# A change to a kernel

A Trainium2 kernel in raw Bass. Each change is traced through the code before it is run; then its result is given, and at the end why.

## The inputs

From the reference program:

~~~python
kernel_name = 'mk_decoder_postln_d1_seqx_r4_95dfd9'
~~~

The reference program's inputs, by name, type and shape:

~~~text
x: float32 [16, 256, 512]
ctx_2048: float32 [16, 256, 512]
L0_attn_Wq: float32 [512, 512]
L0_attn_Wk: float32 [512, 512]
L0_attn_Wv: float32 [512, 512]
L0_attn_Wo: float32 [512, 512]
L0_attn_bo: float32 [512]
L0_attn_lq1: float32 [16]
L0_attn_lq2: float32 [16]
L0_attn_lk1: float32 [16]
L0_attn_lk2: float32 [16]
L0_xattn_decay: float32 [1, 16, 1]
L0_ffn_W_fc: float32 [2048, 512]
L0_ffn_W_proj: float32 [512, 2048]
~~~

## The kernel

This version passes the check below. Parts that the changes do not touch are left out, as marked.

~~~python
from contextlib import ExitStack
import concourse.bass as bass
from concourse import mybir
import numpy as np
F32 = mybir.dt.float32
F32R = mybir.dt.float32r
BF16 = mybir.dt.bfloat16
I32 = mybir.dt.int32
ALU = mybir.AluOpType
ACT = mybir.ActivationFunctionType
AX = mybir.AxisListType.X
P = 128
B, S, D = 16, 256, 512
T = B * S
SB = 512
NSB = T // SB
TT = SB // P
KC = D // P
H = 16
HD = D // H
QD = HD // 2
LANES = P // H
G = SB // LANES
# ... lines 24 to 30 left out
QSCALE = float(QD) ** -0.5
# ... lines 32 to 36 left out
def at(i, per, k):
    return i * per + k
def later(i):
    return not (isinstance(i, int) and i == 0)
# ... lines 41 to 48 left out
def program(nc, x_in, ctx_in, wq, wk, wv, wo, bo, lq1, lq2, lk1, lk2, decay, w_fc, w_proj, out):
    x_t = x_in.rearrange("b s d -> (b s) d").rearrange("(i t p) d -> i p t d", i=NSB, p=P)
# ... lines 51 to 54 left out
    q_scr = nc.dram_tensor("q_scr", [NSB, LANES, D, G], F32, kind="Internal").ap()
    k_scr = nc.dram_tensor("k_scr", [NSB, LANES, D, G], F32, kind="Internal").ap()
    v_scr = nc.dram_tensor("v_scr", [NSB, LANES, D, G], F32, kind="Internal").ap()
    d_scr = nc.dram_tensor("d_scr", [P, H * G], F32, kind="Internal").ap()
    o_scr = nc.dram_tensor("o_scr", [NSB, LANES, D, G], F32, kind="Internal").ap()
# ... lines 60 to 62 left out
    with ExitStack() as stack:
        def sem(name):
            return stack.enter_context(nc.semaphore(name))
# ... lines 66 to 84 left out
        row_max = sb("s", "row_max", [P, 2, G // 2], F32)
        row_sum = sb("s", "row_sum", [P, 2, G // 2], F32)
        row_inv = sb("s", "row_inv", [P, 2, G // 2], F32)
        o_ms = sb("s", "o_ms", [P, G], F32)
        o_rs = sb("s", "o_rs", [P, G], F32)
        nt1 = sb("s", "nt1", [P, G], F32)
        nt2 = sb("s", "nt2", [P, G], F32)
# ... lines 92 to 112 left out
        qbd = sb("y", "qbd", [P, LANES, H, G], F32)
        dbd = sb("z", "dbd", [P, LANES, H, G], F32)
        k2 = sb("c", "k2", [P, 2 * H, G], F32)
        v2 = sb("c", "v2", [P, HD, G], F32)
        sc = sb("c", "sc", [P, 2, G // 2, 2 * H], F32)
        p1 = sb("c", "p1", [P, H, G], F32)
        p2 = sb("c", "p2", [P, H, G // 2], F32)
        diff = sb("c", "diff", [P, H, G], F32)
        o_sb = sb("c", "o_sb", [P, HD, G], F32)
        o_sq = sb("c", "o_sq", [P, 2, SB], F32)
# ... lines 123 to 131 left out
        xb = sb("x", "xb", [P, TT, D], F32)
# ... lines 133 to 148 left out
        ps_f = stack.enter_context(nc.psum_tensor("ps_f", [P, 2, 512], F32))
        ps_s = stack.enter_context(nc.psum_tensor("ps_s", [P, 4, 512], F32))
        ps_o = stack.enter_context(nc.psum_tensor("ps_o", [P, 512], F32))
        ps_t = stack.enter_context(nc.psum_tensor("ps_t", [P, 512], F32))
# ... lines 153 to 168 left out
        s_neg, s_y, s_max, s_cap = sem("s_neg"), sem("s_y"), sem("s_max"), sem("s_cap")
# ... lines 170 to 172 left out
        av_cp, av_sq = sem("av_cp"), sem("av_sq")
# ... lines 174 to 185 left out
        ot_ld, xb_ld, cx_ld = sem("ot_ld"), sem("xb_ld"), sem("cx_ld")
        ot_hi, ot_lo = sem("ot_hi"), sem("ot_lo")
        xb_bias = sem("xb_bias")
        cx_ps, cx_sq = sem("cx_ps"), sem("cx_sq")
        scanned = sem("scanned")
        rs_ps = sem("rs_ps")
        op_ps = sem("op_ps")
        y_done, y_st = sem("y_done"), sem("y_st")
# ... lines 194 to 196 left out
        x2_done = sem("x2_done")
        x2_cp = sem("x2_cp")
        xx_ps, xx_hi, xx_lo = sem("xx_ps"), sem("xx_hi"), sem("xx_lo")
# ... lines 200 to 215 left out
            return w[:, m, k, :] if m < 3 else wo_st[:, part, k, :]
        def rsqrt(step, y, x, t1, t2):
            step(nc.vector.tensor_scalar(y.bitcast(I32), x.bitcast(I32), -0.5, RSQRT_MAGIC, ALU.mult, ALU.add))
            for _ in range(3):
                step(nc.vector.tensor_tensor(t1, y, y, ALU.mult))
                step(nc.vector.scalar_tensor_tensor(out=t2, in0=t1, scalar=-0.5, in1=x, op0=ALU.mult, op1=ALU.mult))
                step(nc.vector.scalar_tensor_tensor(out=y, in0=t2, scalar=1.5, in1=y, op0=ALU.add, op1=ALU.mult))
        CUTS_2 = [0, 5, 10, 15, 20, 29, 33, 37, 42, 46, 51, 55, 60, 64]
        CUTS_1 = [0, 0, 0, 7, 13, 20, 26, 33, 39, 46, 52, 58, 64]
# ... lines 225 to 236 stand in the diff
            for i in range(3):
                body(i, i >= 2, i >= 1, False)
            with eng.Fori(3, NSB) as i:
                body(i, True, True, True)
        LAG = 3
        AT_CTX = [2, 3, 4, 5]
        AT_PROJ = [4, 5, 6, 7]
        AT_SCAN = [9, 10, 11, 12]
        def phase_b(eng, body):
# ... lines 246 to 251 left out
        def _(sp):
            for m, w in enumerate((wq, wk, wv, wo)):
                sp.dma_start(w_raw[:, m, :, :], w.rearrange("(c p) d -> p c d", p=P)).then_inc(wraw_ld[m], 16)
                if m == 1:
                    sp.dma_start(xa[:], x_t[0]).then_inc(xa_ld, 16)
            for n, l in enumerate((lq1, lk1, lq2, lk2)):
                sp.dma_start(lvec[:, n, :], l.rearrange("(a n) -> a n", a=1).to_broadcast([P, QD])).then_inc(lam_ld, 16)
            dec_v = decay.rearrange("a (k q) c -> q (a c) k", q=4)
            for q in range(4):
                sp.dma_start(dec[32 * q:32 * (q + 1), :], dec_v[q].to_broadcast([32, KC]),
                             allow_slow_non_contiguous=True).then_inc(dec_ld, 16)
            for part in range(2):
                sp.wait_ge(wtr_hi, 16)
                sp.wait_ge(wtr_lo, 16)
                sp.dma_start(wo_scr[part], wo_st[:, part, :, :].bitcast(F32)).then_inc(wo_wr, 16)
            def hold(*waits):
                for n, (signal, value) in enumerate(waits):
                    if n and not isinstance(value, int):
                        sp.sem_inc(passed, 1)
                    sp.wait_ge(signal, value)
            def f_written(i, chunks):
                return [(f_wr[n % 3], at(i, 64, 16 * (n // 3 + 1))) for n in chunks]
            def q_load(i, s):
                for t in range(LANES):
                    sp.dma_start(qbd[H * t:H * (t + 1), t, :, :],
                                 q_scr[i, t, s * 256:(s + 1) * 256, :].rearrange("(d a) g -> d a g", a=H)
                                 ).then_inc(qbd_ld, 16)
            def k2_load(i):
                sp.dma_start(k2[:], k_scr[i].rearrange("t (d h) g -> (t d) h g", h=2 * H)).then_inc(k2_ld, 16)
            def v2_load(i):
                hold(*([(av_ps, at(i, 4, 0))] if later(i) else []),
                     *f_written(i, (9, 10, 11)))
                sp.dma_start(v2[:], v_scr[i].rearrange("t (h e) g -> (t h) e g", e=HD)).then_inc(v2_ld, 16)
            def first_half_load(i):
                hold((s_ps, at(i, 4, 0)) if later(i) else (zeroed, 2), *f_written(i, (0, 1, 5, 6, 7)))
                k2_load(i)
                q_load(i, 0)
            def second_half_load(i):
                hold((s_ps, at(i, 4, 2)), *f_written(i, (2, 3)))
                q_load(i, 1)
            def diff_write(i):
                hold((s_diff, at(i, 2, 2)))
                sp.dma_start(d_scr, diff[:].rearrange("p h g -> p (h g)")).then_inc(d_wr, 16)
            def dbd_load(i):
                hold((d_wr, at(i, 16, 16)))
                for t in range(LANES):
                    sp.dma_start(dbd[H * t:H * (t + 1), t, :, :],
                                 d_scr[H * t:H * (t + 1), :].rearrange("a (h g) -> h a g", g=G)
                                 ).then_inc(dbd_ld, 16)
            def o_write(i):
                hold((o_done, i + 1))
                sp.dma_start(o_scr[i].rearrange("t (a e) g -> (t a) e g", e=HD), o_sb[:]).then_inc(o_wr, 16)
            def w2_write(i):
                for r in range(2):
                    hold((wt_ev, at(i, 4, r + 3)))
                    sp.dma_start(w2_scr[:, bass.ds(i * 2 + r, 1), :],
                                 w_st[:, r:r + 1, :]).then_inc(wt_wr[r], 16)
            def body(i, do_2, do_1, do_o, last=False):
                if do_2:
                    v2_load(i - 2)
                if not later(i):
                    sp.dma_start(w_in[:].rearrange("p (r d) -> p r d", d=D), fc_t[i]).then_inc(wt_ld, 16)
                if not last:
                    hold((xt_ps, at(i, 4, 4)))
                    sp.dma_start(xa[:], x_t[i + 1]).then_inc(xa_ld, 16)
                if do_1:
                    first_half_load(i - 1)
                if later(i):
                    hold((wt_ps, at(i, 4, 0)))
                    sp.dma_start(w_in[:].rearrange("p (r d) -> p r d", d=D), fc_t[i]).then_inc(wt_ld, 16)
# ... lines 322 to 329 left out
                hold((wt_ps, at(i, 4, 2)))
                sp.dma_start(w_in[:].rearrange("p (b n) -> p b n", b=4), proj_t[i]).then_inc(wt_ld, 16)
                for r in range(2):
                    hold((wt_ev, at(i, 4, r + 1)))
                    sp.dma_start(w1_scr[:, :, bass.ds(i * 256 + r * P, P)],
# ... lines 335 to 337 left out
            with sp.Fori(3, NSB - 1) as i:
                body(i, True, True, True)
            body(NSB - 1, True, True, True, last=True)
            def ot_load(i):
                for c in range(KC):
                    sp.dma_start(ot[:, c, :].rearrange("p (t g) -> p t g", g=G),
                                 o_scr[i, :, c * P:(c + 1) * P, :].rearrange("t p g -> p t g")).then_inc(ot_ld, 16)
            def load_first(i):
                sp.dma_start(cx[:], ctx_t[i]).then_inc(cx_ld, 16)
                ot_load(i)
            hold((f_ps, at(NSB, 12, 0)), (wo_wr, 32), (o_wr, 16))
            load_first(0)
            sp.dma_start(woh[:].bitcast(F32), wo_scr[0]).then_inc(wo_ld, 16)
            sp.dma_start(wol[:].bitcast(F32), wo_scr[1]).then_inc(wo_ld, 16)
            w2_write(NSB - 1)
            hold(*f_written(NSB - 1, (9, 10, 11)), *((w, at(NSB, 32, 0)) for w in wt_wr))
            sp.dma_start(bob[:], bo.rearrange("(a n) -> a n", a=1).to_broadcast([P, D])).then_inc(bo_ld, 16)
            sp.dma_start(xb[:], x_t[0]).then_inc(xb_ld, 16)
            v2_load(NSB - 2)
            o_write(NSB - 3)
            first_half_load(NSB - 1)
# ... lines 359 to 364 stand in the diff
            hold((s_ps, at(NSB, 4, 0)))
            for half in (slice(0, 2), slice(2, 4)):
# ... lines 367 to 376 stand in the diff
            o_write(NSB - 1)
            def body_b(i, prep, fin):
                if fin:
                    hold((o2_done, at(i, TT, 0)))
                    sp.dma_start(out_t[i - 1], res[:]).then_inc(out_wr, 16)
                if prep:
                    hold((ot_hi, i + 2), (ot_lo, i + 2), (cx_ps, at(i, TT, 2 * TT)))
                    load_first(i + 2)
                    hold((x2_done, at(i, TT, 2 * TT)))
                    sp.dma_start(xb[:], x_t[i + 2]).then_inc(xb_ld, 16)
            body_b(0, True, False)
            with sp.Fori(1, NSB - 2) as i:
# ... lines 389 to 391 left out
            hold((o2_done, at(NSB, TT, 0)))
            sp.dma_start(out_t[NSB - 1], res[:]).then_inc(out_wr, 16)
            sp.wait_ge(out_wr, 16 * NSB)
        @block.tensor
        def _(pe):
            pe.wait_ge(id_set, 2)
            for n in range(16):
# ... lines 399 to 403 left out
                for c in range(KC):
                    last = nc.tensor.transpose(ps_s[:, n % 4, c * P:(c + 1) * P],
                                               w_raw[:, n // 4, c, (n % 4) * P:(n % 4 + 1) * P], ident[:])
                last.then_inc(wtr_ps, 1)
            pe.wait_ge(wtr_hi, 16)
            pe.wait_ge(wtr_lo, 16)
            def x_transpose(i, t):
                if t == 0:
                    pe.wait_ge(xa_ld, at(i, 16, 16))
                    if later(i):
                        pe.wait_ge(wt_ev, at(i - 1, 4, 2))
                elif t == 1:
                    if later(i):
# ... lines 417 to 420 left out
                for k in range(KC):
                    last = nc.tensor.transpose(x_bank(t)[:, k * P:(k + 1) * P], xa[:, t, k * P:(k + 1) * P], ident[:])
                last.then_inc(xt_ps, 1)
            def project(i, n, beside):
                if n >= 2 or later(i):
# ... lines 426 to 430 left out
                for k in range(KC):
                    for w, xx in ((wh, xth), (wh, xtl), (wl, xth)):
                        last = nc.tensor.matmul(ps_f[:, n % 2, :], w[:, n // 4, k, cols], xx[:, k, :],
                                                start=(k == 0 and xx is xth and w is wh),
                                                stop=(k == KC - 1 and w is wl))
                    if k == KC - 1:
                        last.then_inc(f_ps, 1)
                    beside(k)
            def scores(i, c, first, end):
                if first == 0:
                    if c % 2 == 0:
                        pe.wait_ge(qbd_ld, at(i, 256, 128 * (c // 2 + 1)))
                    if c == 0:
# ... lines 444 to 451 stand in the diff
                for g in range(first, end):
                    gg = (c % 2) * (G // 2) + g
                    last = nc.tensor.matmul(bank[:, g, :], qbd[:, :, :, gg].rearrange("p a b -> p (a b)"),
                                            k2[:, :, gg], start=True, stop=True)
                if end == G // 2:
                    last.then_inc(s_ps, 1)
            def mix(i, c, first, end):
                if first == 0:
                    if c == 0:
                        pe.wait_ge(dbd_ld, at(i, 128, 128))
                        pe.wait_ge(v2_ld, at(i, 16, 16))
                        if isinstance(i, int) and i == NSB - 2:
# ... lines 464 to 479 stand in the diff
                    last.then_inc(av_ps, 1)
            def w_transpose(i, u, r):
                pe.wait_ge(wt_ev, at(i, 4, 2 * u + r))
                if r == 0:
                    tiles = TT if u == 0 or isinstance(i, int) and i == NSB - 1 else 2 * TT
                    pe.wait_ge(xt_hi, at(i, TT, tiles))
                    pe.wait_ge(xt_lo, at(i, TT, tiles))
                pe.wait_ge(wt_qs, at(i, 2, u + 1))
                for k in range(4):
# ... lines 489 to 492 left out
                    last = nc.tensor.transpose(ps_t[:, k * P:(k + 1) * P], src, ident[:])
                last.then_inc(wt_ps, 1)
            def woven_scores(i, half, first, end):
                for c in range(2):
                    a, b = max(first - 32 * c, 0), min(end - 32 * c, 32)
                    if a < b:
                        scores(i, 2 * half + c, a, b)
            def woven_mix(i, first, end):
                mix(i, first // 16, first % 16, (end - 1) % 16 + 1)
            def body(i, do_2, do_1, do_o):
# ... lines 503 to 508 left out
                for n in range(12):
                    def beside(k):
# ... lines 511 to 516 left out
                        if n >= 9 and do_2:
                            part = 4 * (n - 9) + k
                            woven_mix(i - 2, CUTS_M[part], CUTS_M[part + 1])
# ... lines 520 to 522 left out
                    if n in W_SECOND and later(i):
                        w_transpose(i - 1, 1, W_SECOND.index(n))
            phase_a(pe, body)
            def ctx_transpose(i, t):
                if t == 0:
                    pe.wait_ge(cx_ld, at(i, 16, 16))
                    if not later(i):
                        pe.wait_ge(wt_ev, at(NSB, 4, 0))
                    elif not (isinstance(i, int) and i == 1):
                        pe.wait_ge(m_step, at(i - 2, M_STEPS, 1))
                else:
                    pe.wait_ge(cx_sq, at(i, TT, t))
                for k in range(KC):
                    last = nc.tensor.transpose(ps_t[:, k * P:(k + 1) * P], cx[:, t, k * P:(k + 1) * P], ident[:])
                last.then_inc(cx_ps, 1)
            def out_project(i, t, beside=None):
# ... lines 539 to 549 stand in the diff
                    pe.wait_ge(y_done, 1)
                rows = slice(t * P, (t + 1) * P)
                for k in range(KC):
                    for a, w in ((oth, woh), (oth, wol), (otl, woh)):
                        last = nc.tensor.matmul(proj_bank(i, t), a[:, k, rows], w[:, k, :],
                                                start=(k == 0 and w is woh and a is oth),
                                                stop=(k == KC - 1 and a is otl))
                    if k == KC - 1:
                        last.then_inc(op_ps, 1)
                    if beside:
                        beside(k)
            def scan_transpose(i, t):
# ... lines 562 to 566 left out
                for k in range(KC):
                    last = nc.tensor.transpose(ps_t[:, k * P:(k + 1) * P], kv[:, k, t * P:(t + 1) * P], ident[:])
                last.then_inc(rs_ps, 1)
            def x2_transpose(i, t):
                bank = x2_bank(i, t)
                pe.wait_ge(x2_done, at(i, TT, TT))
                if t == 0:
                    pe.wait_ge(z_done, at(i, TT, TT))
                if t == 1:
                    pe.wait_ge(y_done, at(i, TT, TT))
                if t >= 2:
                    pe.wait_ge(xx_hi, at(i, TT, t - 1))
                    pe.wait_ge(xx_lo, at(i, TT, t - 1))
                for k in range(KC):
                    last = nc.tensor.transpose(bank[:, k * P:(k + 1) * P], x2n[:, t, k * P:(k + 1) * P], ident[:])
                last.then_inc(xx_ps, 1)
            def up(i, j):
# ... lines 584 to 589 stand in the diff
                    pe.wait_ge(r_done, at(i, HC, j - 1))
                for k in range(KC):
                    for xx in (x2h, x2l):
                        last = nc.tensor.matmul(ps_f[:, j % 2, :], w1[:, k, j * P:(j + 1) * P], xx[:, k, :],
                                                start=(k == 0 and xx is x2h), stop=(k == KC - 1 and xx is x2l))
                last.then_inc(f1_ps, 1)
            def down(i, j):
                pe.wait_ge(hh_done, at(i, HC, j + 1))
                pe.wait_ge(hl_done, at(i, HC, j + 1))
                if j == 0 and later(i):
                    pe.wait_ge(f2_ev, at(i, TT, 0))
                if not later(i) and j % (HC // 2) == 0:
                    pe.wait_ge(w2_ld[j // (HC // 2)], 16)
                for t in range(TT):
                    for a in (hh, hl):
                        last = nc.tensor.matmul(ps_s[:, t, :], a[:, j % 4, t * P:(t + 1) * P], w2[:, j, :],
                                                start=(j == 0 and a is hh), stop=(j == HC - 1 and a is hl))
                last.then_inc(f2_ps, 1)
            def mean_square(i):
                if not later(i):
                    pe.wait_ge(const_ok, 1)
                pe.wait_ge(ha_done, at(i, HC - 1, HC - 1))
                if isinstance(i, int) and i == NSB - 1:
                    pe.wait_ge(m_step, at(i, M_STEPS, 0))
                for t in range(TT):
                    last = nc.tensor.matmul(ps_t[:, t:t + 1], h_acc[:, t * P:(t + 1) * P], ones[:],
                                            start=True, stop=True)
                last.then_inc(ms_ps, 1)
            for n in range(5):
                scores(NSB - 2, 2, 6 * n, 6 * n + (8 if n == 4 else 6))
# ... lines 620 to 623 left out
            for t in range(2):
                out_project(0, t, lambda k: scores(NSB - 2, 3, 16 * t + 4 * k, 16 * t + 4 * (k + 1)))
            ctx_transpose(0, 3)
            for t in range(2, TT):
                out_project(0, t)
            for c in (0, 1):
                scores(NSB - 1, c, 0, G // 2)
            mix(NSB - 2, 0, 0, G // 4)
            mix(NSB - 2, 1, 0, G // 4)
# ... lines 633 to 647 stand in the diff
                    if j == 0 and fin:
                        mean_square(i - 1)
                    if j >= LAG:
                        down(i, j - LAG)
# ... lines 652 to 658 stand in the diff
                for j in range(HC - LAG, HC):
                    if prep and j < HC - 1:
                        x2_transpose(i + 1, 2 * (j - HC + LAG))
                        x2_transpose(i + 1, 2 * (j - HC + LAG) + 1)
                    down(i, j)
            phase_b(pe, body_b)
            mean_square(NSB - 1)
        @block.scalar
        def _(act):
            for n in range(16):
                act.wait_ge(wtr_ps, n + 1)
                m, k = n // 4, n % 4
                for high, raw in zip(weight_columns(m, weight_part(m, k, wh, 0), True),
                                     weight_columns(m, ps_s[:, k, :], False)):
                    last = nc.scalar.activation(high, raw, ACT.Copy, scale=QSCALE if m == 0 else 1.0)
                last.then_inc(wtr_hi, 1)
            act.wait_ge(lam_step, 2)
            nc.scalar.activation(lexp[:], lsum[:], ACT.Exp).then_inc(lam_exp, 1)
            def x_upper(i, t):
                act.wait_ge(xt_ps, at(i, TT, t + 1))
                if t == 0 and later(i):
# ... lines 680 to 682 left out
            def f_copy(i, n):
                act.wait_ge(f_ps, at(i, 12, n + 1))
                if n >= 3 or later(i):
                    act.wait_ge(f_wr[n % 3], at(i, 64, 16 * (n // 3)))
                nc.scalar.activation(f_sb[:, n % 3, :], ps_f[:, n % 2, :], ACT.Copy).then_inc(f_ev, 1)
                act.wait_ge(f_ev, at(i, 12, n + 1))
                act.dma_start((q_scr, k_scr, v_scr)[n // 4][i, :, (n % 4) * P:(n % 4 + 1) * P, :]
                              .rearrange("t f g -> f t g"),
                              f_sb[:, n % 3, :].rearrange("p (t g) -> p t g", g=G)).then_inc(f_wr[n % 3], 16)
            def exps(i, c):
                act.wait_ge(s_sub, at(i, 4, c + 1))
                nc.scalar.activation(sc[:, c % 2, :, :], sc[:, c % 2, :, :], ACT.Exp).then_inc(s_exp, 1)
            def mixed(i, c):
# ... lines 696 to 706 stand in the diff
                    act.wait_ge(wt_pn, at(i, 2, 1))
                elif later(i):
                    act.wait_ge(wt_pn, at(i, 2, 0))
                nc.scalar.activation(w_b[:], w_in[:], ACT.Copy).then_inc(wt_b, 1)
            def w_copy(i, u, r):
                act.wait_ge(wt_ps, at(i, 4, 2 * u + r + 1))
                if u == 1 or later(i):
                    act.wait_ge(wt_wr[r], at(i, 32, 16 * u))
                nc.scalar.activation(w_st[:, r, :], ps_t[:], ACT.Copy).then_inc(wt_ev, 1)
            def body(i, do_2, do_1, do_o):
                for t in range(TT):
                    x_upper(i, t)
                if do_2:
                    exps(i - 2, 2)
                for n in range(12):
                    if do_2 and n >= 9:
                        mixed(i - 2, n - 9)
                    f_copy(i, n)
                    if do_2 and n == 2:
                        exps(i - 2, 3)
                    if n in W_FIRST:
                        w_copy(i, 0, W_FIRST.index(n))
                    if do_1 and n == 6:
                        exps(i - 1, 0)
# ... lines 731 to 734 left out
                    if do_1 and n == 8:
                        exps(i - 1, 1)
                    if n in W_SECOND and later(i):
                        w_copy(i - 1, 1, W_SECOND.index(n))
                if do_2:
                    mixed(i - 2, 3)
# ... lines 741 to 743 left out
            def out_upper(i):
                act.wait_ge(ot_ld, at(i, 64, 64))
                if later(i):
                    act.wait_ge(op_ps, at(i, TT, 0))
                nc.scalar.activation(oth[:], ot[:], ACT.Copy).then_inc(ot_hi, 1)
            def ctx_square(i, t):
                act.wait_ge(cx_ps, at(i, TT, t + 1))
                if t == 0 and later(i):
                    act.wait_ge(rs_ps, at(i, TT, 0))
                nc.scalar.activation(kv[:, :, t * P:(t + 1) * P], ps_t[:].rearrange("p (k t) -> p k t", k=KC),
                                     ACT.Square).then_inc(cx_sq, 1)
            def x2_upper(i, t):
                act.wait_ge(xx_ps, at(i, TT, t + 1))
                if t == 0 and later(i):
                    act.wait_ge(f1_ps, at(i, HC, 0))
                nc.scalar.activation(x2h[:, :, t * P:(t + 1) * P],
                                     x2_bank(i, t).rearrange("p (k t) -> p k t", k=KC),
                                     ACT.Copy).then_inc(xx_hi, 1)
            def hidden(i, j):
                act.wait_ge(f1_ps, at(i, HC, j + 1))
                if j >= 1 or later(i):
                    act.wait_ge(h_done, at(i, HC, j))
                nc.scalar.activation(r_sb[:], ps_f[:, j % 2, :], ACT.Relu).then_inc(r_done, 1)
                act.wait_ge(r_done, at(i, HC, j + 1))
                if j >= 4 or later(i):
                    act.wait_ge(hh_done, at(i, HC, j - 3))
                    act.wait_ge(hl_done, at(i, HC, j - 3))
                    act.wait_ge(hq_done, at(i, HC, j - 3))
                nc.scalar.activation(h_sb[:, j % 4, :], r_sb[:], ACT.Square).then_inc(h_done, 1)
                act.wait_ge(h_done, at(i, HC, j + 1))
# ... lines 774 to 782 stand in the diff
            exps(NSB - 1, 0)
# ... lines 784 to 804 stand in the diff
                    if j == 6:
                        act.wait_ge(x2_done, at(i, TT, TT))
                        if fin:
                            act.wait_ge(o1_done, at(i, TT, 0))
                        else:
                            act.wait_ge(o_wr, at(NSB, 16, 0))
                        nc.scalar.activation(x2c[:], x2n[:], ACT.Copy).then_inc(x2_cp, 1)
                if prep:
                    for t in range(TT):
# ... lines 814 to 817 left out
                for t in range(TT):
                    nc.scalar.activation(res[:, t, :], ps_s[:, t, :], ACT.Copy).then_inc(f2_ev, 1)
            phase_b(act, body_b)
        @block.vector
        def _(v):
            for n in range(16):
# ... lines 824 to 826 left out
                for low, high, raw in zip(weight_columns(m, weight_part(m, k, wl, 1), True),
                                          weight_columns(m, weight_part(m, k, wh, 0), True),
                                          weight_columns(m, ps_s[:, k, :], False)):
                    last = nc.vector.scalar_tensor_tensor(out=low, in0=raw, scalar=QSCALE if m == 0 else 1.0,
                                                          in1=high.bitcast(F32), op0=ALU.mult, op1=ALU.subtract)
                last.then_inc(wtr_lo, 1)
# ... lines 833 to 848 left out
            def soft_first(i, c):
                y = sc[:, c % 2, :, :]
                mx = row_max[:, c % 2, :]
                bank = ps_s[:, 2 * (c % 2):2 * (c % 2) + 2, :].rearrange("p b (g h) -> p (b g) h", h=2 * H)
                v.wait_ge(s_ps, at(i, 4, c + 1))
                nc.vector.tensor_scalar(y, bank, 0.0, -FMAX, ALU.min, ALU.max).then_inc(s_neg, 1)
                v.wait_ge(s_neg, at(i, 4, c + 1))
                nc.vector.scalar_tensor_tensor(out=y, in0=bank, scalar=0.0, in1=y, op0=ALU.max,
                                               op1=ALU.add).then_inc(s_y, 1)
                v.wait_ge(s_y, at(i, 4, c + 1))
                nc.vector.tensor_reduce(out=mx, in_=y, op=ALU.max, axis=AX).then_inc(s_max, 1)
                v.wait_ge(s_max, at(i, 4, c + 1))
                nc.vector.tensor_scalar(mx, mx, FMAX, None, ALU.min).then_inc(s_cap, 1)
                v.wait_ge(s_cap, at(i, 4, c + 1))
                nc.vector.scalar_tensor_tensor(out=y, in0=y, scalar=FMAX,
                                               in1=mx.unsqueeze(2).to_broadcast([P, G // 2, 2 * H]),
                                               op0=ALU.min, op1=ALU.subtract).then_inc(s_sub, 1)
            def soft_second(i, c):
                s, gh = c // 2, c % 2
                groups = slice(gh * (G // 2), (gh + 1) * (G // 2))
# ... lines 869 to 876 left out
                if s == 0:
                    nc.vector.tensor_tensor(p1[:, :, groups], kept, inv.unsqueeze(1).to_broadcast([P, H, G // 2]),
# ... lines 879 to 883 left out
                nc.vector.tensor_tensor(p2[:], kept, inv.unsqueeze(1).to_broadcast([P, H, G // 2]),
                                        ALU.mult).then_inc(s_p2, 1)
                v.wait_ge(s_p2, at(i, 2, gh + 1))
                if gh == 0 and later(i):
# ... lines 888 to 890 left out
            def square_sum(i, c):
                v.wait_ge(av_sq, at(i, 4, c + 1))
                nc.vector.tensor_reduce(out=o_ms[:, c * 16:(c + 1) * 16],
                                        in_=o_sq[:, c % 2, :].rearrange("p (g e) -> p g e", e=HD), op=ALU.add,
                                        axis=AX).then_inc(o_red, 1)
            def rms_scale(i):
# ... lines 897 to 902 left out
                step(nc.vector.tensor_scalar(o_ms[:], o_ms[:], 1.0 / HD, LN_EPS, ALU.mult, ALU.add))
# ... lines 904 to 906 left out
                v.wait_ge(av_cp, at(i, 4, 4))
                nc.vector.tensor_tensor(o_sb[:], o_sb[:], o_rs[:].unsqueeze(1).to_broadcast([P, HD, G]),
                                        ALU.mult).then_inc(o_done, 1)
            def w_signs(i, u):
# ... lines 911 to 920 left out
                elif later(i):
# ... lines 922 to 928 left out
            def body(i, do_2, do_1, do_o):
                for t in range(TT):
                    x_lower(i, t)
                if do_2:
                    soft_first(i - 2, 2)
                if do_o:
                    rms_scale(i - 3)
                if do_2:
                    soft_first(i - 2, 3)
# ... lines 938 to 940 left out
                if do_1:
                    soft_first(i - 1, 0)
                    soft_second(i - 1, 0)
                    soft_first(i - 1, 1)
                    soft_second(i - 1, 1)
                for c in range(4):
                    if do_2:
                        square_sum(i - 2, c)
# ... lines 949 to 951 left out
            def out_lower(i):
                v.wait_ge(ot_ld, at(i, 64, 64))
                v.wait_ge(ot_hi, i + 1)
                if later(i):
                    v.wait_ge(op_ps, at(i, TT, 0))
                nc.vector.tensor_tensor(otl[:], ot[:], oth[:].bitcast(F32), ALU.subtract).then_inc(ot_lo, 1)
            def add_projection(i, t):
                v.wait_ge(op_ps, at(i, TT, t + 1))
                v.wait_ge(xb_bias, at(i, TT, t + 1))
                nc.vector.tensor_tensor(xb[:, t, :], proj_bank(i, t), xb[:, t, :], ALU.add).then_inc(y_done, 1)
                v.wait_ge(y_done, at(i, TT, t + 1))
                nc.vector.bn_stats(stats[:, t, :], xb[:, t, :]).then_inc(y_st, 1)
# ... lines 964 to 992 left out
            def add_scan(i, t):
# ... lines 994 to 996 left out
                nc.vector.scalar_tensor_tensor(out=xb[:, t, :], in0=ps_t[:], scalar=1.0, in1=xb[:, t, :],
                                               op0=ALU.add, op1=ALU.mult).then_inc(z_done, 1)
                v.wait_ge(z_done, at(i, TT, t + 1))
                nc.vector.tensor_scalar(xb[:, t, :], xb[:, t, :], SCAN_CLAMP, -SCAN_CLAMP, ALU.min,
                                        ALU.max).then_inc(z_cap, 1)
                v.wait_ge(z_cap, at(i, TT, t + 1))
                nc.vector.bn_stats(stats[:, t, :], xb[:, t, :]).then_inc(z_st, 1)
            def x2_norm(i):
                if later(i):
                    v.wait_ge(x2_cp, i)
                norm(i, n_step, 2 * N_STEPS, N_STEPS, z_st, xb, x2n, x2_done, eps=LN_EPS * SCAN_SCALE ** 2,
                     var_max=SCAN_VAR_MAX)
            def x2_lower(i, t):
                v.wait_ge(xx_ps, at(i, TT, t + 1))
                v.wait_ge(xx_hi, at(i, TT, t + 1))
                cols = slice(t * P, (t + 1) * P)
                nc.vector.tensor_tensor(x2l[:, :, cols], x2_bank(i, t).rearrange("p (k t) -> p k t", k=KC),
                                        x2h[:, :, cols].bitcast(F32), ALU.subtract).then_inc(xx_lo, 1)
            def hidden_lower(i, j):
                v.wait_ge(hh_done, at(i, HC, j + 1))
                v.wait_ge(h_done, at(i, HC, j + 1))
                if j >= 4 or later(i):
# ... lines 1019 to 1041 left out
            def x1_norm(i):
                norm(i, n_step, 2 * N_STEPS, 0, y_st, xb, xb, x1_done, scale=SCAN_SCALE)
            v.wait_ge(dec_ld, 64)
            rms_scale(NSB - 3)
            out_lower(0)
            soft_first(NSB - 2, 2)
            add_projection(0, 0)
            soft_second(NSB - 2, 2)
            add_projection(0, 1)
            soft_first(NSB - 2, 3)
            soft_second(NSB - 2, 3)
            add_projection(0, 2)
            add_projection(0, 3)
            x1_norm(0)
            for c in (0, 1):
                soft_first(NSB - 1, c)
                soft_second(NSB - 1, c)
                scan(0, (2 * c, 2 * c + 1))
            square_sum(NSB - 2, 0)
# ... lines 1061 to 1080 stand in the diff
                    hidden_lower(i, j)
                    if fin:
                        if j == 0:
                            hidden_rms(i - 1)
                        if j in (1, 3):
                            add_hidden(i - 1, j - 1)
                            add_hidden(i - 1, j)
# ... lines 1088 to 1096 stand in the diff
                        if j == 8:
                            x1_norm(i + 1)
                        if j in AT_SCAN:
                            add_scan(i + 1, AT_SCAN.index(j))
                        if j == 12:
                            x2_norm(i + 1)
                if prep:
                    for t in range(TT):
                        x2_lower(i + 1, t)
# ... lines 1106 to 1111 left out
        def _(pool):
# ... lines 1113 to 1125 left out
                    nc.gpsimd.tensor_tensor(w_pos[:], w_pos[:], w_neg[:], ALU.subtract).then_inc(wt_q, 1)
                    pool.wait_ge(wt_q, at(i, 2, u + 1))
                    nc.gpsimd.tensor_tensor(w_in[:].rearrange("p (q w) -> p q w", w=WGROUP),
                                            w_pos[:].rearrange("p (q w) -> p q w", w=WGROUP),
                                            gscale[:].unsqueeze(2).to_broadcast([P, 2 * D // WGROUP, WGROUP]),
                                            ALU.mult).then_inc(wt_qs, 1)
            phase_a(pool, body)
            def add_bias(i, t):
                if t == 0:
# ... lines 1135 to 1145 stand in the diff
                    if j == 0:
                        if fin:
                            pool.wait_ge(ms_ps, i)
                        nc.gpsimd.tensor_tensor(h_acc[:], src, src, ALU.mult).then_inc(hq_done, 1)
                        pool.wait_ge(hq_done, at(i, HC, 1))
                        continue
                    if j >= 2:
                        pool.wait_ge(ha_done, at(i, HC - 1, j - 1))
                    nc.gpsimd.tensor_tensor(h_sq[:], src, src, ALU.mult).then_inc(hq_done, 1)
# ... lines 1155 to 1172 left out
~~~

## The check

Each version is built for the chip and then run in the instruction-level simulator with its race detector on. The run must end, and the outputs must be finite and agree with the reference within bounds. A version can fail by a data race, a semaphore race, a deadlock, NaN or inf, wrong values, a read of memory that it has not written, or a refusal by the build. The simulator fills memory that was never written with NaN and refuses most reads of bytes that still belong to an earlier tile.

## Change 1, to the kernel above

~~~diff
--- before.py
+++ after.py
@@ -225,12 +225,16 @@
         CUTS_M = [0, 5, 10, 16, 21, 26, 32, 37, 42, 48, 53, 58, 64]
         W_FIRST = (7, 8)
         W_SECOND = (1, 2)
-        def mix_bank(c):
-            return ps_s[:, 0, :] if c % 2 == 0 else ps_o[:]
+        def mix_bank(i, c):
+            if c % 2 == 0:
+                return ps_f[:, 0, :] if isinstance(i, int) and i == NSB - 2 else ps_s[:, 0, :]
+            return ps_o[:]
         def x_bank(t):
             return ps_t[:] if t % 2 == 0 else ps_f[:, 0, :]
         def proj_bank(i, t):
-            return (ps_f[:, 0, :], ps_f[:, 1, :], ps_o[:])[t % 3] if not later(i) else ps_o[:]
+            if isinstance(i, int) and i == 1:
+                return ps_f[:, t % 2, :]
+            return ps_o[:] if later(i) else (ps_f[:, 0, :], ps_f[:, 1, :], ps_o[:])[t % 3]
         def x2_bank(i, t):
             return ps_t[:] if t % 2 == 0 else ps_o[:] if later(i) else ps_f[:, 1, :]
         def phase_a(eng, body):
@@ -359,6 +363,10 @@
             diff_write(NSB - 2)
             dbd_load(NSB - 2)
             second_half_load(NSB - 1)
+            hold((ot_hi, 1), (ot_lo, 1), (op_ps, TT), (cx_ps, TT))
+            load_first(1)
+            hold((x2_done, TT))
+            sp.dma_start(xb[:], x_t[1]).then_inc(xb_ld, 16)
             diff_write(NSB - 1)
             v2_load(NSB - 1)
             dbd_load(NSB - 1)
@@ -367,10 +375,6 @@
                 sp.dma_start(w1[:, half, :].bitcast(F32), w1_scr[:, half, :]).then_inc(w1_ld, 16)
                 if half.start == 0:
                     o_write(NSB - 2)
-            hold((ot_hi, 1), (ot_lo, 1), (cx_ps, TT))
-            load_first(1)
-            hold((x2_done, TT))
-            sp.dma_start(xb[:], x_t[1]).then_inc(xb_ld, 16)
             hold((av_ps, at(NSB, 4, 0)))
             for half in (slice(0, HC // 2), slice(HC // 2, HC)):
                 sp.dma_start(w2[:, half, :].bitcast(F32), w2_scr[:, half, :]).then_inc(w2_ld[half.start > 0], 16)
@@ -444,8 +448,8 @@
                         pe.wait_ge(k2_ld, at(i, 16, 16))
                     if c >= 2 or later(i):
                         pe.wait_ge(s_y, at(i, 4, c - 1))
+                    before = 0 if isinstance(i, int) and i == NSB - 1 else 3
                     if c == 2 and later(i):
-                        before = 1 if isinstance(i, int) and i == NSB - 1 else 3
                         pe.wait_ge(av_cp, at(i - 1, 4, before))
                         pe.wait_ge(av_sq, at(i - 1, 4, before))
                 bank = ps_s[:, 2 * (c % 2):2 * (c % 2) + 2, :].rearrange("p b (g h) -> p (b g) h", h=2 * H)
@@ -464,16 +468,14 @@
                             pe.wait_ge(y_done, TT)
                         if isinstance(i, int) and i == NSB - 1:
                             pe.wait_ge(s_y, at(NSB, 4, -1))
-                        else:
+                        elif not (isinstance(i, int) and i == NSB - 2):
                             pe.wait_ge(s_y, at(i + 1, 4, 1))
-                    if c == 2 and isinstance(i, int) and i == NSB - 2:
-                        pe.wait_ge(s_y, at(NSB, 4, -1))
                     if c >= 2 or later(i):
                         pe.wait_ge(av_cp, at(i, 4, c - 1))
                         pe.wait_ge(av_sq, at(i, 4, c - 1))
                 for g in range(first, end):
                     gg = c * (G // 4) + g
-                    last = nc.tensor.matmul(mix_bank(c)[:, g * HD:(g + 1) * HD],
+                    last = nc.tensor.matmul(mix_bank(i, c)[:, g * HD:(g + 1) * HD],
                                             dbd[:, :, :, gg].rearrange("p a b -> p (a b)"), v2[:, :, gg],
                                             start=True, stop=True)
                 if end == G // 4:
@@ -539,11 +541,18 @@
                 if t == 0:
                     pe.wait_ge(ot_hi, i + 1)
                     pe.wait_ge(ot_lo, i + 1)
+                    if isinstance(i, int) and i == 1:
+                        pe.wait_ge(av_cp, at(NSB - 1, 4, -1))
+                        pe.wait_ge(av_sq, at(NSB - 1, 4, -1))
+                        pe.wait_ge(xx_hi, TT)
+                        pe.wait_ge(xx_lo, TT)
                     if not later(i):
                         pe.wait_ge(wo_ld, 32)
                         pe.wait_ge(f_ev, at(NSB, 12, 0))
                         pe.wait_ge(av_cp, at(NSB - 2, 4, 0))
                         pe.wait_ge(av_sq, at(NSB - 2, 4, 0))
+                elif isinstance(i, int) and i == 1:
+                    pe.wait_ge(y_done, at(i, TT, t - 1))
                 elif later(i):
                     pe.wait_ge(y_done, at(i, TT, t))
                 elif t == 3:
@@ -584,6 +593,7 @@
                 if j == 0:
                     if not later(i):
                         pe.wait_ge(w1_ld, 32)
+                        pe.wait_ge(y_done, 2 * TT)
                     pe.wait_ge(xx_hi, at(i, TT, TT))
                     pe.wait_ge(xx_lo, at(i, TT, TT))
                 if j >= 2 or later(i):
@@ -633,15 +643,16 @@
             for t in range(TT):
                 scan_transpose(0, t)
                 scores(NSB - 1, 2, 8 * t, 8 * (t + 1))
-            scores(NSB - 1, 3, 0, G // 2)
+            mix(NSB - 2, 2, 0, G // 4)
             x2_transpose(0, 0)
             x2_transpose(0, 1)
-            for c in (2, 3):
-                mix(NSB - 2, c, 0, G // 4)
+            scores(NSB - 1, 3, 0, G // 2)
             x2_transpose(0, 2)
             x2_transpose(0, 3)
-            for c in range(4):
-                mix(NSB - 1, c, 0, G // 4)
+            mix(NSB - 2, 3, 0, G // 4)
+            out_project(1, 0)
+            for t in range(1, TT):
+                out_project(1, t, lambda k: woven_mix(NSB - 1, CUTS_M[4 * t - 4 + k], CUTS_M[4 * t - 3 + k]))
             def body_b(i, prep, fin):
                 for j in range(HC):
                     up(i, j)
@@ -652,7 +663,7 @@
                     if prep:
                         if j in AT_CTX:
                             ctx_transpose(i + 1, AT_CTX.index(j))
-                        if j in AT_PROJ:
+                        if j in AT_PROJ and later(i):
                             out_project(i + 1, AT_PROJ.index(j))
                         if j in AT_SCAN:
                             scan_transpose(i + 1, AT_SCAN.index(j))
@@ -696,11 +707,11 @@
                 act.wait_ge(av_ps, at(i, 4, c + 1))
                 if c == 0 and later(i):
                     act.wait_ge(o_wr, at(i, 16, 0))
-                nc.scalar.activation(o_sb[:, :, c * 16:(c + 1) * 16], mix_bank(c).rearrange("p (g e) -> p e g", e=HD),
+                nc.scalar.activation(o_sb[:, :, c * 16:(c + 1) * 16], mix_bank(i, c).rearrange("p (g e) -> p e g", e=HD),
                                      ACT.Copy).then_inc(av_cp, 1)
                 if c >= 2:
                     act.wait_ge(o_red, at(i, 4, c - 1))
-                nc.scalar.activation(o_sq[:, c % 2, :], mix_bank(c), ACT.Square).then_inc(av_sq, 1)
+                nc.scalar.activation(o_sq[:, c % 2, :], mix_bank(i, c), ACT.Square).then_inc(av_sq, 1)
             def w_round(i, u):
                 act.wait_ge(wt_ld, at(i, 32, 16 * (u + 1)))
                 if u == 1:
@@ -774,9 +785,10 @@
                 if j >= 4 or later(i):
                     act.wait_ge(f2_ps, at(i, HC, j - 3))
                 nc.scalar.activation(hh[:, j % 4, :], h_sb[:, j % 4, :], ACT.Copy).then_inc(hh_done, 1)
-            for t in range(3):
-                ctx_square(0, t)
+            ctx_square(0, 0)
             out_upper(0)
+            ctx_square(0, 1)
+            ctx_square(0, 2)
             exps(NSB - 2, 2)
             ctx_square(0, 3)
             exps(NSB - 2, 3)
@@ -784,21 +796,22 @@
             exps(NSB - 1, 1)
             mixed(NSB - 2, 0)
             mixed(NSB - 2, 1)
+            out_upper(1)
             exps(NSB - 1, 2)
-            exps(NSB - 1, 3)
+            mixed(NSB - 2, 2)
             x2_upper(0, 0)
             x2_upper(0, 1)
-            mixed(NSB - 2, 2)
-            mixed(NSB - 2, 3)
+            exps(NSB - 1, 3)
             x2_upper(0, 2)
             x2_upper(0, 3)
+            mixed(NSB - 2, 3)
             for c in range(4):
                 mixed(NSB - 1, c)
             def body_b(i, prep, fin):
                 for j in range(HC):
                     hidden(i, j)
                     if prep:
-                        if j == 1:
+                        if j == 1 and later(i):
                             out_upper(i + 1)
                         if j in AT_CTX:
                             ctx_square(i + 1, AT_CTX.index(j))
@@ -1061,20 +1074,22 @@
             square_sum(NSB - 2, 1)
             for t in range(TT):
                 add_scan(0, t)
+            soft_first(NSB - 1, 2)
             x2_norm(0)
-            soft_first(NSB - 1, 2)
+            x2_lower(0, 0)
+            x2_lower(0, 1)
+            out_lower(1)
             soft_first(NSB - 1, 3)
             soft_second(NSB - 1, 2)
             soft_second(NSB - 1, 3)
-            x2_lower(0, 0)
-            x2_lower(0, 1)
+            x2_lower(0, 2)
+            x2_lower(0, 3)
             square_sum(NSB - 2, 2)
             square_sum(NSB - 2, 3)
             rms_scale(NSB - 2)
-            x2_lower(0, 2)
-            x2_lower(0, 3)
-            for c in range(4):
-                square_sum(NSB - 1, c)
+            for t in range(TT):
+                add_projection(1, t)
+                square_sum(NSB - 1, t)
             rms_scale(NSB - 1)
             def body_b(i, prep, fin):
                 for j in range(HC):
@@ -1088,9 +1103,9 @@
                         if j == 4:
                             out_norm(i - 1)
                     if prep:
-                        if j == 2:
+                        if j == 2 and later(i):
                             out_lower(i + 1)
-                        if j in AT_PROJ:
+                        if j in AT_PROJ and later(i):
                             add_projection(i + 1, AT_PROJ.index(j))
                         if j in (6, 7):
                             scan(i + 1, range(2 * j - 12, 2 * j - 10))
@@ -1135,11 +1150,12 @@
                     pool.wait_ge(xb_ld, at(i, 16, 16))
                 nc.gpsimd.tensor_tensor(xb[:, t, :], xb[:, t, :], bob[:], ALU.add).then_inc(xb_bias, 1)
             pool.wait_ge(bo_ld, 16)
-            for t in range(TT):
-                add_bias(0, t)
+            for i in range(2):
+                for t in range(TT):
+                    add_bias(i, t)
             def body_b(i, prep, fin):
                 for j in range(HC):
-                    if j < TT and prep:
+                    if j < TT and prep and later(i):
                         add_bias(i + 1, j)
                     pool.wait_ge(h_done, at(i, HC, j + 1))
                     src = h_sb[:, j % 4, :]
~~~

### Trace

1. The hunks in order:
- `mix_bank(i, c)`: even chunks of block 6 (NSB = 8) move from `ps_s[:, 0]` to `ps_f[:, 0]`. `proj_bank(1, t)` becomes `ps_f[:, t % 2]`.
- SP: `load_first(1)` and the second `xb` load move ahead of `diff_write(NSB - 1)`, with `(op_ps, TT)` added.
- `scores`: `before` is 0 for block 7. `mix`: the `s_y` waits of block 6 go.
- `out_project(1, ·)`: new waits. `up(0, 0)`: `y_done >= 8`.
- PE, ACT, DVE and Pool: the tail is reordered, and block 1's projection leaves `body_b(0)`.

2. Does `ps_f[:, 0]` have an owner when `mix(6, 0)` writes it? `out_project(0, 0)` and `(0, 3)` wrote it. The read is `add_projection`, and mix has `pe.wait_ge(y_done, TT)` for block 6. The f copies precede that through `f_ev` 96. Chunk 1 in `ps_o` is covered by the same `y_done`. Chunk 2 returns to bank 0 after `av_cp`/`av_sq` >= 25, and chunk 3 to `ps_o` after 26. ACT reads through the same `mix_bank(i, c)`, and both calls there are changed. The integer test is true only in the tail: the looped mixes use `i - 2` up to 5.

3. Removed `s_y` waits of block 6: they protected `ps_s[:, 0]`, no longer written by that block. `scores(7, 2)` writes `ps_s` banks 0 and 1 after `s_y` >= 29, the read of chunk (7, 0). With `before = 0` it needs only 24 evacuations, block 5's last; block 6 has no mix in that bank. `scores(7, 3)` waits for 30.

4. `mix(7, 0)` writes `ps_s[:, 0]` after `s_y` >= 31, so `soft_first(7, 2)` has finished both its PSUM reads. `soft_first(7, 3)` reads banks 2 and 3 only. Chunk 1 needs `av_cp` 28 for `ps_o`, chunk 2 needs 29, chunk 3 needs 30.

5. `out_project(1, t)`. Bank 0 was last used by `mix(6, 2)`: `av_cp` and `av_sq` at(7, 4, -1) = 27 close it. Bank 1 was last used by `x2_transpose(0, 3)`: `xx_hi`/`xx_lo` >= 4 close it. t = 2 waits `y_done` 5, t = 3 waits 6, one per bank reuse. `CUTS_M` indices run 0..11 with successor 12, inside 13 entries; each piece stays in one 16-group chunk ([10,16], [16,21], [26,32], [42,48]).

6. Does `up(0, j)` overwrite a projection? `y_done >= 2 * TT` covers both banks. `down(0, 0)` writes all of `ps_s`: it needs `hh_done`, which comes after `f1_ps`, `up(0, 0)`, `y_done` 8, `add_projection(1, 3)`, and that follows `square_sum(7, 2)` on DVE, which waited `av_sq` 31. So the last read of `ps_s[:, 0]` is ordered.

7. Previously `out_upper(1)` followed `mixed(7, 3)` on ACT and so gave `ps_o` to later users. Now it is early. Who next uses `ps_o`? `x2_transpose(1, 1)` in `body_b(0)`. It waits `x2_done` 8, from `x2_norm(1)`, which follows `rms_scale(7)` with `av_cp` 32 and `square_sum(7, 3)` with `av_sq` 32. Closed through DVE waits.

8. SP moves. `ot` is reloaded after `ot_hi` 1 and `ot_lo` 1, `cx` after `cx_ps` 4, `xb` after `x2_done` 4. `o_scr[1]` is landed: `o_write(5)` held `o_done` 6, and `mixed(5, 0)` had waited `o_wr` 80. Waiters on `ot_ld` 64 have passed before further increments. `oth`/`otl` of block 1 are written after `op_ps` 4, so block 0's matmuls have read them.

9. Deadlock, by following the heads. SP stops at `x2_done` 4. DVE reaches `x2_norm(0)` after `soft_first(7, 2)`, which needs `scores(7, 2)`; its qbd half was issued by `second_half_load(7)` before the stop. PE passes `mix(6, 0..1)` using loads already issued. ACT's `out_upper(1)` needs `ot_ld` 128, issued before the `x2_done` hold. Then `exps(7, 2)`, `mixed(6, 2)` (o_red 25), and `x2_upper(0, 0)`. DVE's two `x2_lower` follow, then `out_lower(1)`, then `soft_first(7, 3)`, with `scores(7, 3)` on PE depending on `s_y` 30 only. `exps(7, 3)` follows; `soft_second(7, 3)` releases `diff_write(7)`.

10. Second half: `v2_load(7)` needs `av_ps` 28, given by `mix(6, 3)`, ahead of `out_project(1, 0)`. `dbd_load(7)` sits behind it, so dbd and v2 are free. `mixed(7, 0)` needs `o_wr` 112: `o_write(6)` follows `s_ps` 32 and `o_done` 7, and `rms_scale(6)` precedes `add_projection(1, 0)`. DVE then alternates. `square_sum(7, 0)` needs chunk 0, complete at k = 2 of t = 1. `square_sum(7, 2)` needs chunk 2, complete at k = 0 of t = 3; `add_projection(1, 3)` then needs `op_ps` 8 at k = 3, preceded by chunk 3's wait `av_cp` 30. `mixed(7, 2)` needs `o_red` 29. No cycle.

11. `o_sq[0]` in `mixed(7, 0)` against `square_sum(6, 2)`: `o_wr` 112 implies `rms_scale(6)`, after both sums. Closed.

12. Pool: `add_bias(1, 0)` waits `xb_ld` 32 and the `body_b(0)` copy is skipped by `later(i)`; the same holds for `out_upper`, `out_lower`, `out_project` and `add_projection`. Each of block 1's operations therefore occurs exactly once. `stats` of block 1 waits for `x1_norm(1)` at j = 8; the fin work is off in `body_b(0)`.

13. Early `out_upper(0)`: is an ordering lost for a shared region? `ctx_square(0, 0)` still comes first, carrying `wt_ev` 32 through `ctx_transpose(0, 0)`, and `ot_ld` carries `f_ps` 96. Only ordering with score pieces of block 6 is dropped.

14. `x2_upper(0, 0)` and `x2_lower(0, 0)` now run before `scores(7, 3)` and `soft_first(7, 3)` end. If `x2h` or `x2l` shared region "c" with `k2` or `sc`, this would race. Their allocations are in left-out lines. `x2_upper` prints no wait on attention buffers, whereas `x2c` has `o_wr`; nothing printed shows such sharing.

15. Forecast: no printed line shows a fault. The riskiest access is `out_project(1, ·)` into `ps_f`, closed by the 27-count, `xx_hi`/`xx_lo` and `y_done` waits, and by `up`'s `y_done` 8. The remaining doubt is the unseen placement of `x2h`/`x2l`, which could make a data race. A pass is expected.

Verdict before the run: it passes the check (chance of passing: 77 in 100).

### Result

The version passed the check.

## Why change 1 passed

A near version failed with a data race:

~~~text
PsumBankConflict: PSUM bank conflict (core 0): PE WRITE(ps_f) and the earlier DVE READ(ps_f) both use PSUM bank 0, partitions 0-31, and nothing orders them: the earlier instruction is DVE instruction #630 and engine PE is only synchronized with DVE instructions through #627.
Prior Instruction I-6064 : DVE TensorTensor wait:S[xb_bias]>=7 out=[dt.float32@xb_101_set+1024:[[2048, 128], [1, 512]]] in=[dt.float32@ps_f_set:[[1024, 128], [1, 512]], dt.float32@xb_101_set+1024:[[2048, 128], [1, 512]]] op=AluOpType.add  update:S[y_done]++1
[cut]
~~~

From that version to this one:

~~~diff
--- before.py
+++ after.py
@@ -594,4 +594,5 @@
                     if not later(i):
                         pe.wait_ge(w1_ld, 32)
+                        pe.wait_ge(y_done, 2 * TT)
                     pe.wait_ge(xx_hi, at(i, TT, TT))
                     pe.wait_ge(xx_lo, at(i, TT, TT))
~~~

The easiest place to break was the handover of `ps_f` from block 1's projection to the MLP. `proj_bank(1, t)` is now `ps_f[:, t % 2]`, and `out_project(1, t)` runs in the tail just ahead of `body_b(0)`. There, `up(0, j)` writes `ps_f[:, j % 2, :]`.

The other waits in `up(0, 0)` do not cover DVE's reads. `w1_ld` concerns SP loads, and `xx_hi`/`xx_lo` at 4 concern block 0's transposes. `r_done` is skipped for j = 0 and 1.

Within the projection, `out_project(1, 3)` waits `y_done` 6, which is `add_projection(1, 1)`. That leaves `add_projection(1, 2)` (bank 0) and `(1, 3)` (bank 1) unordered with `up(0, 0)` and `up(0, 1)`. `pe.wait_ge(y_done, 2 * TT)` waits for 8, both adds.

The near version lacks only that line. Its message names a DVE add with `xb_bias` >= 7 and `xb` offset 1024, so t = 2 of block 1, reading bank 0 against a PE write; the writer is likely `up(0, 0)`. PE was synchronized through #627, likely the add of t = 1. `bn_stats`, `square_sum(7, 1)` and then #630 fit after it.

The deciding rule is the message's: two engines on one bank and quadrant need an ordering. The Trainium skill's PSUM page says the same.

On a chip. No chip run of this version is shown, and a pass in the simulator leaves that open.

The trace in hindsight. The forecast was right. Step 6 decided it: it asked whether `up(0, j)` overwrites a projection and closed both banks with `y_done` 8, the line the near version lacks. The counts in steps 2 to 5 and 7 to 12 recompute.

Step 13 is false in "Only ordering with score pieces of block 6 is dropped": `out_upper(0)` also no longer follows `ctx_square(0, 1)` and `ctx_square(0, 2)`.

Step 14 claims too much in saying that both "now run before `scores(7, 3)`" ends: no printed wait orders them with the end of those scores, either way. The order holds for `soft_first(7, 3)`.

Step 14's doubt about where `x2h` and `x2l` lie rested on left-out lines. The pass shows that the simulator found no race there; the layout stays unprinted.

To carry over. When a producer is moved to a PSUM bank that a later phase writes, check that the next writer waits for the last read of every bank used; the producer's own reuse waits stop two reads short with two banks.
